# A change to a kernel

A Trainium2 kernel in raw Bass. Each change is traced through the code before it is run; then its result is given, and at the end why.

## The inputs

From the reference program:

~~~python
kernel_name = 'mk_prb_d1_jaxref_r8_0bf9f9'
~~~

The reference program's inputs, by name, type and shape:

~~~text
L0_attn_hidden_states: float32 [2, 1024, 512]
L0_attn_W_in: float32 [2048, 512]
L0_attn_conv_w: float32 [1024, 4]
L0_attn_conv_b: float32 [1024]
L0_attn_Wx: float32 [64, 1024]
L0_attn_dt_ln_w: float32 [32]
L0_attn_b_ln_w: float32 [16]
L0_attn_c_ln_w: float32 [16]
L0_attn_Wdt: float32 [1024, 32]
L0_attn_dt_bias: float32 [1024]
L0_attn_A: float32 [1024, 16]
L0_attn_D_param: float32 [1024]
L0_attn_W_out: float32 [512, 1024]
L0_ffn_qweight_gu: uint32 [64, 2752]
L0_ffn_qzeros_gu: uint32 [4, 344]
L0_ffn_scales_gu: float32 [4, 2752]
L0_ffn_g_idx_gu: int32 [512]
L0_ffn_qweight_down: uint32 [172, 512]
L0_ffn_qzeros_down: uint32 [10, 64]
L0_ffn_scales_down: float32 [10, 512]
L0_ffn_g_idx_down: int32 [1376]
~~~

## The kernel

This version passes the check below. Parts that the changes do not touch are left out, as marked.

~~~python
from contextlib import ExitStack
import concourse.bass as bass
from concourse import mybir
ALU = mybir.AluOpType
ACT = mybir.ActivationFunctionType
F32 = mybir.dt.float32
F32R = mybir.dt.float32r
U32 = mybir.dt.uint32
I32 = mybir.dt.int32
P = 128
T = 512
HID = 512
KT = HID // P
D = 1024
NC = D // P
N = 16
R = 32
# ... lines 18 to 29 left out
STEPS = NC * SPC
FIRST = 0
NA, NBR = 3, 3
# ... lines 33 to 35 left out
HEAD = 8
EXP_LEAD = 2
POOL_LAG = 3
SUM_LAG = 3
# ... lines 40 to 44 left out
EARLY = -10
DTZ_STEP = [13 * q - 4 for q in range(1, NC // 2)]
ROWS_STEP = 60
LOAD_X_STEP = 10
LN_STEP = 30
# ... lines 50 to 58 left out
def since(slots, s):
    return next(d for d in range(1, STEPS) if slots[s - d] == slots[s])
# ... lines 61 to 67 left out
def items(s):
    order = block_items(s)
# ... lines 70 to 72 left out
    order += [("xt", t) for t in at(XT_STEP, s)]
    order += [("u", c) for c in at(U_STEP, s)]
    if s == MS_STEP:
        order.append(("ms", 0))
    if s == DTZ0_STEP:
        order += [("dtz", 0), ("dtz", 1)]
    order += [("wout", c) for c in at(WOUT_STEP, s)]
    if s - STEPS >= EARLY:
        order += block_items(s - STEPS)
    return order
ITERATION = [*range(HEAD, STEPS), *range(HEAD)]
ALL_ITEMS = [x for s in ITERATION for x in items(s)]
AHEAD = {x for s in range(EARLY, HEAD) for x in block_items(s)} | {("wout", NC - 1)}
E_ORDER = [x for s in range(EARLY, STEPS) for x in block_items(s) if x[0] != "up"]
PSUM_ORDER = [x for x in ALL_ITEMS if x[0] not in ("down", "wout")]
RING_A = [x for x in ALL_ITEMS if x[0] in ("gate", "u", "wout")]
# ... lines 89 to 94 stand in the diff
UNIT |= {("g", j): 3 * NC + 2 * j for j in range(NF)}
UNIT |= {("up", j): 3 * NC + 2 * j + 1 for j in range(NF)}
UNIT |= {("down", j): 3 * NC + 2 * NF + j for j in range(NF)}
UNITS = len(UNIT)
KIND = {n: kind for kind, n in UNIT.items()}
VEC_LINKS = 110
ACT_LINKS = 4
def build(nc, x, W_in, conv_w, conv_b, Wx, dt_ln_w, b_ln_w, c_ln_w, Wdt, dt_bias, A, D_param, W_out,
          qw_gu, qz_gu, sc_gu, idx_gu, qw_d, qz_d, sc_d, idx_d, consts, out):
# ... lines 104 to 110 stand in the diff
    ctx = ExitStack()
    with ctx:
        def sb(name, shape, dt=F32):
            return ctx.enter_context(nc.sbuf_tensor(name, shape, dt))
        def sem(name):
            return ctx.enter_context(nc.semaphore(name))
        units = nc.dram_tensor("weight_units", [UNITS, P, 2 * T], F32, kind="Internal").ap()
        bc_dram = nc.dram_tensor("bc_rows", [2 * N, T], F32, kind="Internal").ap()
        bc_all = sb("bc_all", [P, 2 * N * T])
        B_bc = bc_all[:, 0:N * T].rearrange("p (n t) -> p n t", n=N)
        C_bc = bc_all[:, N * T:2 * N * T].rearrange("p (n t) -> p n t", n=N)
        ring_a = sb("ring_a", [P, NA, 2, T], F32R)
        ring_b = sb("ring_b", [P, NBR, 2, T], F32R)
        ssm = sb("ssm", [P, (NDA + NHB) * PAIR * T])
        dA = ssm[:, 0:NDA * PAIR * T].rearrange("p (b k t) -> p b k t", b=NDA, k=PAIR)
        hb = ssm[:, NDA * PAIR * T:].rearrange("p (b k t) -> p b k t", b=NHB, k=PAIR)
        xT = sb("xT", [P, 2, KT, T], F32R)
# ... lines 128 to 133 left out
        y_hl = sb("y_hl", [P, 2, T], F32R)
        u_raw = sb("u_raw", [P, NCV, T + HALO])
        conv = sb("conv", [P, NCV, T])
        e_cg = sb("e_cg", [P, T])
        sp_l = sb("sp_l", [P, 2, T])
        delta = sb("delta", [P, 4, T])
        du = sb("du", [P, 2, T])
        ud = sb("ud", [P, 2, T])
        xdn = sb("xdn", [P, T])
        WxT = sb("WxT", [P, NC, XP])
        WdtT = sb("WdtT", [P, D])
        A_sb = sb("A_sb", [P, NC, N])
        cst = sb("cst", [P, consts.shape[1]])
        ident = cst[:, 0:P]
        mean_m = cst[:, P:2 * P]
        row_col = cst[:, 2 * P:2 * P + 1]
# ... lines 150 to 156 stand in the diff
        dtb = sb("dtb", [P, NC])
        dpar = sb("dpar", [P, NC])
        lnw = sb("lnw", [P, 1])
        carry = sb("carry", [P, NC * N])
        halo = sb("halo", [P, NC, HALO])
        st6 = sb("st6", [P, KT, 6])
        mv = sb("mv", [P, KT, 2])
        rstd = sb("rstd", [P, KT])
        nmr = sb("nmr", [P, KT])
        ps = ctx.enter_context(nc.psum_tensor("ps", [P, 8, T], F32))
        acc = ps[:, 0:4, :]
        PB = [ps[:, 4, :], ps[:, 5, :]]
        Y = ps[:, 6, :]
        M = ps[:, 7, :]
        const_full = sem("const_full"); vec_full = sem("vec_full")
        zeroed = sem("zeroed")
# ... lines 173 to 187 left out
        bc_stored = sem("bc_stored")
# ... lines 189 to 197 left out
        cv_ready = sem("cv_ready"); ue_ready = sem("ue_ready"); u_ready = sem("u_ready")
        sq_ready = sem("sq_ready"); xdn_ready = sem("xdn_ready")
        rows_full = sem("rows_full"); rows_added = sem("rows_added"); rows_left = sem("rows_left")
# ... lines 201 to 210 left out
        def wait(eng, semaphore, count):
            if not (isinstance(count, int) and count <= 0):
                eng.wait_ge(semaphore, count)
        def iteration(i, kind):
            back = kind in AHEAD
            return (0, -1) if i is None else (i, -back)
        def psum_at(i, shift, kind):
            pos = PSUM_ORDER.index(kind)
            bank, size = pos % 2, len(PSUM_ORDER)
            per = len(range(bank, size, 2))
            prologue = len([k for k in range(PSUM_PRE, size) if k % 2 == bank])
            return (bank, size * i + (size * shift + size - PSUM_PRE + pos + 1),
                    per * i + (per * shift + prologue + pos // 2 + 1))
        def psum_use(i, kind):
            return psum_at(*iteration(i, kind), kind)
        def psum_free(eng, i, kind):
            bank, _, nth = psum_use(i, kind)
            wait(eng, p_read[bank], nth - 1)
        def fill(ring, pre, slots, i, shift, kind):
# ... lines 230 to 236 stand in the diff
                eng.wait_ge(a_full[slot], 16 * times)
                return ring_a, slot
            slot, times = fill(RING_B, B_PRE, NBR, *iteration(i, kind), kind)
            eng.wait_ge(b_full[slot], 16 * times)
            return ring_b, slot
        WORDS = 2 * F * KT
        win_tiles = [ssm[:, 0:NC * HID].rearrange("p (r h) -> p r h", r=NC), u]
        words = bc_all[:, 0:WORDS].bitcast(U32).rearrange("p (k f) -> p k f", k=KT)
        wout_nat = bc_all[:, WORDS:WORDS + HID // P * D].rearrange("p (f d) -> p f d", f=HID // P)
        dword_tiles = [u, wout_nat[:, 0:HID // P, 0:HID]]
        dwords = [dword_tiles[j // NC][:, j % NC, :].bitcast(U32) for j in range(NF)]
        didx = u_raw[:].rearrange("p b t -> p (b t)")[0:G_D, 0:F]
        sc_raw = ssm[0:G_GU, 0:2 * F]
        z_int = ssm[0:G_GU, 2 * F:4 * F].bitcast(U32)
        qz_raw = ssm[0:G_GU, 4 * F:4 * F + F // 4].bitcast(U32)
        gidx = ffn_e[0:G_GU, :]
# ... lines 253 to 272 left out
        def unit_view(tile, n):
            kind, k = KIND[n]
            if kind in ("g", "up") and width(k) < P:
                return tile.rearrange("p a (k f) -> p a k f", k=KT)[:, :, :, 0:width(k)]
# ... lines 277 to 281 left out
        def unit_used(sp, i, shift, kind):
            if kind[0] == "down":
                wait(sp, down_done, NF * i + (NF * shift + kind[1] + 1))
            elif kind == ("wout", NC - 1):
                wait(sp, wout_done, chunk_no(i, NC * shift + NC - 1))
            elif kind[0] == "wout":
                wait(sp, wout_done, chunk_no(i, NC * shift + kind[1]))
            else:
                wait(sp, p_full, psum_at(i, shift, kind)[1])
        def load_down_words(sp):
            full = F // P
            for r in range(8):
                for tile, lo, hi in ((dword_tiles[0], 0, NC), (dword_tiles[1], NC, full)):
                    sp.dma_start(tile[r:P:8, 0:hi - lo, :].bitcast(U32),
                                 qw_d[P // 8 * lo:P // 8 * hi, :].rearrange("(j w) f -> w j f", w=P // 8)
                                 ).then_inc(dwords_full, 16)
                sp.dma_start(dwords[full][r:F - full * P:8, :], qw_d[P // 8 * full:, :]).then_inc(dwords_full, 16)
        def out_project(pe, into_acc, i, c):
            _, slot = unit_slot(pe, i, ("wout", c % NC))
            pe.wait_ge(yl_ready, chunk_no(i, c))
            into_acc(ring_a, slot, P, y_hl, wout_done, last_of_block=c == -1)
        block = ctx.enter_context(nc.Block())
        @block.sync
        def _(sp):
            def load_x(m, block_no):
                for t in range(KT):
                    sp.dma_start(lnx[t], x_tok[block_no, t]).then_inc(ln_full, 16)
            win_v = W_in.rearrange("(r p) h -> p r h", p=P)
            sp.dma_start(cst[:], consts).then_inc(const_full, 16)
            sp.dma_start(win_tiles[0], win_v[:, 0:NC, :]).then_inc(win_full[0], 16)
            sp.dma_start(u[:], win_v[:, NC:2 * NC, :]).then_inc(win_full[1], 16)
            sp.dma_start(wout_nat, W_out.rearrange("(f p) d -> p f d", p=P)).then_inc(wout_full, 16)
            load_x(FIRST, 0)
            for n in range(UNITS):
                if n == NC:
                    sp.wait_ge(prep_mm, NC)
                    sp.dma_start(sc_raw, sc_gu).then_inc(scale_full, 16)
                    sp.dma_start(qz_raw, qz_gu).then_inc(scale_full, 16)
                    for r in range(8):
                        sp.dma_start(words[r:P:8, :, :],
                                     qw_gu.rearrange("(k w) f -> w k f", k=KT)).then_inc(words_full, 16)
                if n == DEQ + 1:
                    sp.wait_ge(prep_mm, DEQ)
                    load_down_words(sp)
                sp.wait_ge(prep_lo, n + 1)
                sp.dma_start(unit_dram(n), unit_view(stage[n % STAGES].bitcast(F32), n)).then_inc(stored[n % STAGES], 16)
            for k in range(STAGES):
                sp.wait_ge(stored[k], 16 * len(range(k, UNITS, STAGES)))
            def load(i, shift, kind):
                ring, pre, slots, tile, full = ((RING_A, A_PRE, NA, ring_a, a_full) if kind in RING_A
# ... lines 332 to 337 stand in the diff
                    unit_used(sp, i, shift - (before < 0), ring[before])
                sp.dma_start(unit_view(tile[:, pos % slots].bitcast(F32), n), unit_dram(n)).then_inc(
                    full[pos % slots], 16)
            for kind in ALL_ITEMS[ALL_ITEMS.index(("u", 0)):]:
                if kind in UNIT:
                    load(0, -1, kind)
            for kind in RING_A[-NA:]:
# ... lines 345 to 363 stand in the diff
                for k, (a, b) in enumerate(((0, 0), (0, 1), (1, 0))):
                    last = nc.tensor.matmul(psum, stat(a), mov(b), start=start and k == 0, stop=stop and k == 2,
                                            skip_group_check=True)
                return last
            pe.wait_ge(const_full, 16)
            pe.wait_ge(wsmall_full, 32)
            for c in range(NC):
                last = nc.tensor.transpose(ps[:, 4, c * XP:(c + 1) * XP], wx_nat[:, c * P:(c + 1) * P],
                                           ident[0:XP, 0:XP])
            for c in range(NC):
                last = nc.tensor.transpose(ps[0:R, 5 + c // 4, c % 4 * P:(c % 4 + 1) * P], wdt_nat[:, c, :], ident)
            last.then_inc(small_t, 1)
            for n in range(UNITS):
                kind, k = KIND[n]
                if n in (0, NC):
                    pe.wait_ge(win_full[n // NC], 16)
# ... lines 380 to 392 left out
                for f in range(KT):
# ... lines 394 to 396 left out
                    elif kind == "wout":
                        last = nc.tensor.transpose(bank, wout_nat[:, f, k * P:(k + 1) * P], ident)
                    elif kind in ("g", "up"):
# ... lines 400 to 413 left out
            def project(i, kind, bank, w):
                ring, slot = unit_slot(pe, i, kind)
                psum_free(pe, i, kind)
                for f in range(KT):
                    last = parts3(PB[bank][0:w, :], lambda a: ring[:, slot, a, f * P:f * P + w],
                                  lambda b: xT[:, b, f, :], f == 0, f == KT - 1)
                last.then_inc(p_full, 1)
            def into_acc(ring, slot, rows, hl, done, first=False, last_of_block=False):
                for t in range(KT):
                    last = parts3(acc[:, t, :], lambda a: hl[0:rows, a, t * P:(t + 1) * P],
                                  lambda b: ring[0:rows, slot, b, :], first, last_of_block)
                last.then_inc(done, 1)
            def transposes(i, t):
# ... lines 427 to 429 left out
                for f in range(KT):
                    last = nc.tensor.transpose(PB[bank][:, f * P:(f + 1) * P], lnx[t][:, f * P:(f + 1) * P], ident)
                last.then_inc(p_full, 1)
            def x_project(m, c):
                if c == 0:
                    wait(pe, xdn_ready, m)
                pe.wait_ge(u_ready, NC * m + (c + 1))
# ... lines 437 to 453 left out
            def state_sum(i, s):
                c, g = divmod(s, SPC)
                if PREADD[s]:
                    pe.wait_ge(pair_added, added_no(i, s))
                else:
                    pe.wait_ge(p_done, step_no(i, s))
                if g == 0:
                    pe.wait_ge(y_added, chunk_no(i, c - 1))
                pairs = 1 if PREADD[s] else PAIR
                for k in range(pairs):
                    last = nc.tensor.matmul(Y, ident, dA[:, DA_SLOT[s], k, :], start=(g == 0 and k == 0),
                                            stop=(g == SPC - 1 and k == pairs - 1), skip_group_check=True)
                last.then_inc(nsum_done, 1)
            def mlp(i, s):
                for kind in block_items(s):
                    bank, _, _ = psum_use(i, kind)
                    project(i, kind, bank, width(kind[1]) if kind[0] in ("g", "up") else P)
            def front(i, m, s):
                for t in at(XT_STEP, s):
                    if t == 0:
                        pe.wait_ge(ln_norm, m + 1)
                    transposes(i, t)
                for c in at(U_STEP, s):
                    if c == 0:
                        pe.wait_ge(xt_ready, KT * m + KT)
                    bank, _, _ = psum_use(i, ("u", c))
                    project(i, ("u", c), bank, P)
                for c in at(WX_STEP, s):
                    x_project(m, c)
                if s == MS_STEP:
                    mean_squares(i, m)
# ... lines 485 to 491 stand in the diff
                for k in (0, 1):
                    for q in at(DTZ_STEP, s - k):
                        delta_rows(i, 2 * q + 2 + k, None)
                for j in at(DOWN_STEP, s):
                    _, slot = unit_slot(pe, i, ("down", j))
                    pe.wait_ge(hl_ready, NF * i + (j + 1))
# ... lines 498 to 511 stand in the diff
                if s - STEPS >= EARLY:
# ... lines 513 to 523 stand in the diff
            def link(ins, i):
                links[i is not None] += 1
                ins.then_inc(act_link, 1)
                n = links[i is not None]
                act.wait_ge(act_link, n if i is None else ACT_LINKS * i + (links[0] + n))
            act.dma_start(wx_nat, Wx).then_inc(wsmall_full, 16)
            act.dma_start(wdt_nat, Wdt.rearrange("(c p) r -> p c r", p=P)).then_inc(wsmall_full, 16)
            act.dma_start(gidx.bitcast(I32), idx_gu.unsqueeze(0).broadcast_to([G_GU, HID])).then_inc(scale_full, 16)
            act.dma_start(didx.bitcast(I32), idx_d.unsqueeze(0).broadcast_to([G_D, F])).then_inc(dscale_full, 16)
            act.dma_start(dsc_raw, sc_d).then_inc(dscale_full, 16)
            act.dma_start(dqz_raw, qz_d).then_inc(dscale_full, 16)
            act.dma_start(cw[:], conv_w.rearrange("(c p) k -> p c k", p=P)).then_inc(vec_full, 16)
            for tile, vec in ((cb, conv_b), (dtb, dt_bias), (dpar, D_param)):
                act.dma_start(tile[:], vec.rearrange("(c p) -> p c", p=P),
                              allow_slow_non_contiguous=True).then_inc(vec_full, 16)
            act.dma_start(A_sb[:], A.rearrange("(c p) n -> p c n", p=P)).then_inc(vec_full, 16)
            for lo, hi, vec in ((0, R, dt_ln_w), (R, R + N, b_ln_w), (R + N, XP, c_ln_w)):
# ... lines 541 to 545 left out
            def layer_norm(m):
                act.wait_ge(ln_stats, m + 1)
                for t in range(KT):
# ... lines 549 to 566 left out
            act.sem_inc(rows_left, 16)
            def x_high(i, t):
                bank, full, _ = psum_use(i, ("xt", t))
                act.wait_ge(p_full, full)
                nc.scalar.copy(xT[:, 0, :, t * P:(t + 1) * P],
                               PB[bank].rearrange("p (k t) -> p k t", k=KT)).then_inc(xh_ready, 1)
            def u_evacuate(i, m, c):
                bank, full, _ = psum_use(i, ("u", c))
                act.wait_ge(p_full, full)
                if m is not FIRST or c >= NCV:
                    act.wait_ge(u_ready, NC * m + (c - NCV + 1))
# ... lines 578 to 580 left out
            def u_tanh(m, c):
                act.wait_ge(cv_ready, NC * m + (c + 1))
                if m is not FIRST or c >= 1:
                    act.wait_ge(u_ready, NC * m + c)
# ... lines 585 to 595 left out
            def store_bc(m):
                act.wait_ge(xdn_ready, m + 1)
                act.dma_start(bc_dram, xdn[R:XP, :]).then_inc(bc_stored, 16)
# ... lines 599 to 607 left out
            def softplus(i, q):
# ... lines 609 to 611 left out
                link(nc.scalar.activation(sp_l[:], sp_l[:], ACT.Exp, scale=-1.0), i)
                nc.scalar.activation(sp_l[:], sp_l[:], ACT.Ln, bias=1.0).then_inc(sp_ready, 1)
            def skip(i, c):
                act.wait_ge(yl_ready, chunk_no(i, c - 2))
                act.wait_ge(u_ready, NC * i + (c + 1))
                nc.scalar.activation(ud[:, c % 2, :], u[:, c % NC, :], ACT.Copy,
                                     scale=dpar[:, c % NC:c % NC + 1]).then_inc(ud_ready, 1)
            def y_high(i, c):
                act.wait_ge(y_gated, chunk_no(i, c))
                act.wait_ge(wout_done, chunk_no(i, c - 1))
                nc.scalar.copy(y_hl[:, 0, :], ud[:, c % 2, :]).then_inc(yh_ready, 1)
# ... lines 623 to 631 left out
            def rows_leave(i):
                for t in range(KT):
                    act.wait_ge(rows_added, KT * i + (t + 1))
                    act.dma_start(out_tok[loop_block[0], t], lnx[t]).then_inc(rows_left, 16)
# ... lines 636 to 644 left out
            def tanh_buffer_free(i, kind):
                pos = E_ORDER.index(kind)
                before, n = E_ORDER[pos - 1]
                if before == "g":
                    wait(act, h_ready, NF * i + (n + 1 - NF * (pos == 0)))
                else:
                    act.wait_ge(gate_ready, chunk_no(i, n - NC * (pos == 0)))
# ... lines 652 to 678 left out
            def front(i, m, s):
                for t in at(XT_STEP, s - 1):
                    x_high(i, t)
                for c in at(U_STEP, s - 1):
                    u_evacuate(i, m, c)
                for c in at(U_STEP, s - 3):
                    u_tanh(m, c)
                if s == MS_STEP:
                    squares(m)
                    root_mean(i, m)
                if s == DTZ0_STEP:
                    store_bc(m)
                if s == DTZ0_STEP + 1:
                    softplus_in(i, 0, NC // 2 * m, NC * m - 2)
                    softplus_in(i, 1, NC // 2 * m, NC * m - 2)
                    softplus(i, 0)
                if s == DTZ0_STEP + 2:
# ... lines 696 to 712 stand in the diff
                    for q in at(DTZ_STEP, s - 1 - k):
# ... lines 714 to 724 stand in the diff
            for k in range(STAGES):
                act.wait_ge(stored[k], 16 * len(range(k, UNITS, STAGES)))
            for s in range(XT_STEP[0], STEPS):
                front(None, FIRST, s)
                if s - STEPS >= EARLY:
                    mlp(0, s - STEPS)
            skip(0, 0)
            for s in range(EXP_LEAD):
                decay(0, s)
# ... lines 734 to 749 stand in the diff
                nc.gpsimd.memset(tile.bitcast(F32), 0.0).then_inc(zeroed, 1)
            def rsqrt_var(m):
                pool.wait_ge(ln_var, m + 1)
                nc.gpsimd.tensor_tensor(rstd[:], rstd[:], minus_half.broadcast_to([P, KT]),
                                        ALU.pow).then_inc(ln_pow, 1)
            rsqrt_var(FIRST)
            for n in range(DEQ, UNITS):
                pool.wait_ge(prep_hi, n + 1)
                nc.gpsimd.tensor_tensor(unit_view(stage[n % STAGES][:, 1:2, :], n),
                                        unit_view(w_deq[n % 2].rearrange("p (a t) -> p a t", a=1), n),
                                        unit_view(stage[n % STAGES][:, 0:1, :], n).bitcast(F32),
                                        ALU.subtract).then_inc(prep_lo, 1)
            pool.sem_inc(dbu_done, STEPS)
            pool.sem_inc(yl_ready, NC)
            def y_low(i, c):
                pool.wait_ge(yh_ready, chunk_no(i, c))
                nc.gpsimd.tensor_tensor(y_hl[:, 1, :], ud[:, c % 2, :], y_hl[:, 0, :].bitcast(F32),
                                        ALU.subtract).then_inc(yl_ready, 1)
            def mlp(i, s):
                for j in at(HIGH_STEP, s - 1):
                    w = width(j)
                    pool.wait_ge(hh_ready, NF * i + (j + 1))
                    nc.gpsimd.tensor_tensor(h_hl[0:w, 1, :], ffn_u[0:w, :], h_hl[0:w, 0, :].bitcast(F32),
                                            ALU.subtract).then_inc(hl_ready, 1)
            def pair_sum(i, s):
                if PREADD[s]:
# ... lines 776 to 782 stand in the diff
                if c == 0:
                    pool.wait_ge(bb_full[g], 16 * (i + 1))
                pool.wait_ge(p_done, step_no(i, s - since(HB_SLOT, s)))
                nc.gpsimd.tensor_tensor(hb[:, HB_SLOT[s], :, :], B_bc[:, g * PAIR:(g + 1) * PAIR, :],
                                        du[:, c % 2, :].unsqueeze(1).broadcast_to([P, PAIR, T]),
                                        ALU.mult).then_inc(dbu_done, 1)
                if not first or s >= POOL_LAG:
                    pair_sum(i, s - POOL_LAG)
# ... lines 791 to 809 stand in the diff
            def link(ins, i=None):
                links[i is not None] += 1
                ins.then_inc(vec_link, 1)
                n = links[i is not None]
                dve.wait_ge(vec_link, n if i is None else VEC_LINKS * i + (links[0] + n))
            def group_rows(idx, groups, tmp, pick_rows, n, parts):
                link(nc.vector.tensor_scalar(tmp, idx.bitcast(I32), 0.0, float(groups), ALU.is_lt, ALU.mult))
                link(nc.vector.tensor_tensor(tmp, tmp, idx.bitcast(I32), ALU.add))
                link(nc.vector.tensor_scalar(tmp, tmp, 0.0, float(groups - 1), ALU.max, ALU.min))
                for lo in range(parts):
                    link(nc.vector.tensor_scalar(pick_rows[LOW * lo:LOW * lo + groups, :], tmp,
                                                 row_col[0:groups, :], None, ALU.is_equal))
            def scale_rows(raw, zero_words, zeros, groups, parts, rows):
                zv = zeros.rearrange("g (w k) -> g w k", k=8)
                for k in range(8):
                    last = nc.vector.tensor_scalar(zv[:, :, k], zero_words, 4 * k, 15, ALU.logical_shift_right,
                                                   ALU.bitwise_and)
                link(last)
                nc.vector.tensor_scalar(rows[0:groups, :], zeros, 1.0, None, ALU.add)
                link(nc.vector.tensor_copy(parts[0:groups, :], raw))
# ... lines 830 to 832 left out
            link(nc.vector.tensor_copy(shift[:], row_col))
            link(nc.vector.tensor_scalar(shift[:], shift[:], 7, 2, ALU.bitwise_and, ALU.logical_shift_left))
# ... lines 835 to 839 left out
            def ln_statistics(i, m):
                dve.wait_ge(ln_full, 16 * KT * (m + 1))
                for t in range(KT):
                    last = nc.vector.bn_stats(st6[:, t, :], lnx[t])
                link(last, i)
                nc.vector.memset(rstd[:], 0.0)
                for t in range(KT):
                    last = nc.vector.bn_aggr(mv[:, t, :], st6[:, t, :])
                link(last, i)
# ... lines 849 to 859 left out
            link(nc.vector.tensor_scalar(cb[:], cb[:], 0.5, None, ALU.mult))
# ... lines 861 to 866 left out
            for n in range(DEQ, UNITS):
# ... lines 868 to 878 left out
                else:
# ... lines 880 to 883 left out
                    wi, Z, S, W = (t.rearrange("p (k f) -> p k f", k=KT)[:, :, 0:w] for t in
# ... lines 885 to 887 left out
                link(nc.vector.tensor_scalar(wi, src, shift[0:rows, :], 15, ALU.logical_shift_right,
                                             ALU.bitwise_and))
                dve.wait_ge(prep_mm, n + 1)
                link(nc.vector.tensor_tensor(wi.bitcast(F32), wi, Z, ALU.subtract))
# ... lines 892 to 904 left out
            dve.sem_inc(rows_added, KT)
            def x_low(i, t):
                bank, _, _ = psum_use(i, ("xt", t))
                m_count = (t + 1) if i is None else KT * i + (KT + t + 1)
                dve.wait_ge(xh_ready, m_count)
                nc.vector.tensor_tensor(xT[:, 1, :, t * P:(t + 1) * P],
                                        PB[bank].rearrange("p (k t) -> p k t", k=KT),
                                        xT[:, 0, :, t * P:(t + 1) * P].bitcast(F32), ALU.subtract
                                        ).then_inc(p_read[bank], 1)
                if t == KT - 1:
                    for b in range(2):
                        _, _, read = psum_use(i, ("xt", KT - 2 + b))
                        dve.wait_ge(p_read[psum_use(i, ("xt", KT - 2 + b))[0]], read)
                    dve.sem_inc(xt_ready, KT)
            def taps(i, m, c):
                bank, _, read = psum_use(i, ("u", c))
                dve.wait_ge(p_read[bank], read)
                link(nc.vector.tensor_scalar(u_raw[:, c % NCV, 0:HALO], halo[:, c, :],
                                             limit(lim0, m), limit(lim0 + nlim, m),
                                             ALU.min, ALU.max), i)
                nc.vector.tensor_copy(halo[:, c, :], u_raw[:, c % NCV, T:T + HALO])
                for k in range(TAPS - 1):
                    ins = nc.vector.scalar_tensor_tensor(conv[:, c % NCV, :], u_raw[:, c % NCV, k:k + T],
                                                         cw[:, c, k:k + 1], conv[:, c % NCV, :], ALU.mult, ALU.add)
                    if k < TAPS - 2:
                        link(ins, i)
                ins.then_inc(cv_ready, 1)
            def u_silu(i, m, c):
# ... lines 933 to 935 left out
                nc.vector.scalar_tensor_tensor(u[:, c, :], e_cg[:], 1.0, conv[:, c % NCV, :], ALU.add,
                                               ALU.mult).then_inc(u_ready, 1)
            def norm_rows(i, m):
                bank, _, read = psum_use(i, ("ms", 0))
                dve.wait_ge(p_read[bank], read)
                if m is not FIRST:
                    dve.wait_ge(bc_stored, 16 * m)
                link(nc.vector.reciprocal(sp_l[0:XP, 0, :], sp_l[0:XP, 0, :]), i)
# ... lines 944 to 949 left out
            def du_rows(c, chunks, pairs):
# ... lines 951 to 953 left out
                dve.wait_ge(u_ready, chunks + 1)
                nc.vector.tensor_tensor(du[:, c % 2, :], delta[:, c % 4, :], u[:, c, :],
                                        ALU.mult).then_inc(du_ready, 1)
            def keep_state(i, s):
                c, g = divmod(s % STEPS, SPC)
                dve.wait_ge(scan_done, step_no(i, s))
                n = c * N + g * PAIR
                return nc.vector.tensor_copy(carry[:, n:n + PAIR], hb[:, HB_SLOT[s], :, T - 1])
            def times_c(i, s):
                c, g = divmod(s, SPC)
                if c == 0:
                    dve.wait_ge(cb_full[g], 16 * (i + 1))
                nc.vector.tensor_tensor(dA[:, DA_SLOT[s], :, :], hb[:, HB_SLOT[s], :, :],
                                        C_bc[:, g * PAIR:(g + 1) * PAIR, :], ALU.mult).then_inc(p_done, 1)
            loop_block = [None]
            def mlp(i, s):
                for j in at(UP_STEP, s - 1):
# ... lines 971 to 974 left out
                    link(nc.vector.scalar_tensor_tensor(ffn_g[0:w, :], ffn_e[0:w, :], 1.0, ffn_g[0:w, :],
                                                        ALU.add, ALU.mult), loop_block[0])
# ... lines 977 to 990 left out
                if s == MS_STEP + 1:
                    norm_rows(i, m)
                if s == DTZ0_STEP + 2:
                    delta_pair(NC // 2 * m)
                if s == STEPS - 1:
                    du_rows(0, NC * m, NC // 2 * m)
            def add_rows(i):
                dve.wait_ge(rows_full, 16 * KT * i)
                dve.wait_ge(wout_done, chunk_no(i, -1))
                for t in range(KT):
                    nc.vector.tensor_tensor(lnx[t], acc[:, t, :], lnx[t], ALU.add).then_inc(rows_added, 1)
            def gated_y(i, c):
                dve.wait_ge(nsum_done, step_no(i, SPC * (c + 1) - 1))
                dve.wait_ge(ud_ready, chunk_no(i, c))
                dve.wait_ge(gate_ready, chunk_no(i, c))
                nc.vector.tensor_tensor(ud[:, c % 2, :], Y, ud[:, c % 2, :], ALU.add).then_inc(y_added, 1)
# ... lines 1007 to 1013 stand in the diff
                    states = carry[:, c * N:(c + 1) * N]
                    link(nc.vector.tensor_scalar(states, states, limit(lim0, i), limit(lim0 + nlim, i), ALU.min,
                                                 ALU.max), loop)
                if g == 3 and not (first and c == 0):
                    gated_y(i, c - 1)
                dve.wait_ge(exp_done, step_no(i, s))
                dve.wait_ge(dbu_done, step_no(i, s))
                before = not first or s >= 1
                for k in range(PAIR):
                    if k == 1 and before:
                        keep_state(i, s - 1).then_inc(vec_link, 1)
                        links[loop is not None] += 1
                        mark = links[loop is not None]
                    n = c * N + g * PAIR + k
                    last = nc.vector.tensor_tensor_scan(hb[:, HB_SLOT[s], k, :], dA[:, DA_SLOT[s], k, :],
                                                        hb[:, HB_SLOT[s], k, :], carry[:, n:n + 1],
                                                        ALU.mult, ALU.add)
                last.then_inc(scan_done, 1)
                if before:
                    dve.wait_ge(vec_link, mark if loop is None else VEC_LINKS * loop + (links[0] + mark))
                    times_c(i, s - 1)
                mlp(i, s)
                for q in at(DTZ_STEP, s - 4):
# ... lines 1037 to 1051 stand in the diff
                if s - STEPS >= EARLY:
# ... lines 1053 to 1059 stand in the diff
                    step(i, s)
# ... lines 1061 to 1066 stand in the diff
        "L0_ffn_g_idx_gu", "L0_ffn_qweight_down", "L0_ffn_qzeros_down", "L0_ffn_scales_down",
        "L0_ffn_g_idx_down"]
def constants(batch, length):
    import numpy as np
    per = length // T
    blocks = batch * per
# ... lines 1073 to 1079 stand in the diff
    return np.concatenate(cols, axis=1)
def kernel(**inputs):
    import concourse.bacc as bacc
    import numpy as np
    from concourse.bass_utils import run_bass_kernel_spmd
    nc = bacc.Bacc("TRN2", target_bir_lowering=False, num_devices=1, dynamic_dma_scratch_size=1024)
    arrays, args = {}, []
    for name in _INS:
        a = np.ascontiguousarray(inputs[name])
        arrays[name] = a
        args.append(nc.dram_tensor(name, a.shape, mybir.dt.from_np(a.dtype), kind="ExternalInput").ap())
    shape = arrays[_INS[0]].shape
    arrays["consts"] = constants(shape[0], shape[1])
    args.append(nc.dram_tensor("consts", arrays["consts"].shape, F32, kind="ExternalInput").ap())
    args.append(nc.dram_tensor("out", shape, F32, kind="ExternalOutput").ap())
    build(nc, *args)
    r = run_bass_kernel_spmd(nc, [arrays], core_ids=[0])
    return r.results[0]["out"]
~~~

## The check

Each version is built for the chip and then run in the instruction-level simulator with its race detector on. The run must end, and the outputs must be finite and agree with the reference within bounds. A version can fail by a data race, a semaphore race, a deadlock, NaN or inf, wrong values, a read of memory that it has not written, or a refusal by the build. The simulator fills memory that was never written with NaN and refuses most reads of bytes that still belong to an earlier tile.

## Change 1, to the kernel above

~~~diff
--- before.py
+++ after.py
@@ -89,6 +89,7 @@
 RING_B = [x for x in ALL_ITEMS if x[0] in ("g", "up", "down")]
 PSUM_PRE = PSUM_ORDER.index(("xt", 0))
 A_PRE, B_PRE = RING_A.index(("u", 0)), RING_B.index(("g", 0))
+FOR_NEXT = {x for x in ALL_ITEMS if x[0] == "u" or x in AHEAD and x[0] != "wout"}
 UNIT = {("u", c): c for c in range(NC)}
 UNIT |= {("gate", c): NC + c for c in range(NC)}
 UNIT |= {("wout", c): 2 * NC + c for c in range(NC)}
@@ -104,7 +105,8 @@
     tokens = x.shape[0] * x.shape[1]
     BLOCKS = tokens // T
     PER_SEQ = x.shape[1] // T
-    assert BLOCKS > 0
+    LAST = BLOCKS - 1
+    assert LAST > 0
     assert len(RING_A) % NA == 0 and len(RING_B) % NBR == 0 and len(set(ALL_ITEMS)) == len(ALL_ITEMS)
     x_tok = x.rearrange("b (k t p) h -> (b k) t p h", p=P, t=T // P)
     out_tok = out.rearrange("b (k t p) h -> (b k) t p h", p=P, t=T // P)
@@ -150,7 +152,7 @@
         minus_half = cst[:, 2 * P + 1:2 * P + 2]
         eps_rms = cst[:, 2 * P + 2:2 * P + 3]
         lim0 = 2 * P + 3
-        nlim = BLOCKS + 1
+        nlim = BLOCKS
         shift = sb("shift", [P, 1], U32)
         cw = sb("cw", [P, NC, TAPS])
         cb = sb("cb", [P, NC])
@@ -230,7 +232,9 @@
             pos = ring.index(kind)
             per = len(ring) // slots
             prologue = len([k for k in range(pre, len(ring)) if k % slots == pos % slots])
-            return pos % slots, per * i + (per * shift + prologue + pos // slots + 1)
+            left_out = (len([k for k in range(pos % slots, pos, slots) if ring[k] in FOR_NEXT])
+                        if isinstance(i, int) and i + shift == LAST else 0)
+            return pos % slots, per * i + (per * shift + prologue + pos // slots + 1 - left_out)
         def unit_slot(eng, i, kind):
             if kind in RING_A:
                 slot, times = fill(RING_A, A_PRE, NA, *iteration(i, kind), kind)
@@ -332,6 +336,8 @@
                                                 else (RING_B, B_PRE, NBR, ring_b, b_full))
                 pos, n = ring.index(kind), UNIT[kind]
                 before = pos - slots
+                while isinstance(i, int) and i + shift == LAST and before >= 0 and ring[before] in FOR_NEXT:
+                    before -= slots
                 if shift and ring[before][0] == "wout" and before >= pre:
                     sp.wait_ge(full[pos % slots], 16 * fill(ring, pre, slots, 0, -1, ring[before])[1])
                 elif not (shift and before < pre):
@@ -345,19 +351,24 @@
                 if kind[0] == "wout":
                     slot, times = fill(RING_A, A_PRE, NA, 0, -1, kind)
                     sp.wait_ge(a_full[slot], 16 * times)
-            with sp.Fori(0, BLOCKS) as i:
+            def iteration_loads(i, final=False):
                 for s in ITERATION:
                     if s == ROWS_STEP:
-                        sp.wait_ge(u_ready, NC * i + 2 * NC)
+                        if final:
+                            sp.wait_ge(rows_left, 16 * KT * i + 16)
+                        else:
+                            sp.wait_ge(u_ready, NC * i + 2 * NC)
                         for t in range(KT):
                             sp.dma_start(lnx[t], x_tok[i, t]).then_inc(rows_full, 16)
-                    if s == LOAD_X_STEP:
-                        following = sp.snap((i + 1) % BLOCKS)
+                    if s == LOAD_X_STEP and not final:
                         sp.wait_ge(rows_left, 16 * KT * i + 16)
-                        load_x(i + 1, following)
+                        load_x(i + 1, i + 1)
                     for kind in items(s):
-                        if kind in UNIT:
+                        if kind in UNIT and not (final and kind in FOR_NEXT):
                             load(i, 0, kind)
+            with sp.Fori(0, LAST) as i:
+                iteration_loads(i)
+            iteration_loads(LAST, True)
         @block.tensor
         def _(pe):
             def parts3(psum, stat, mov, start, stop):
@@ -485,7 +496,7 @@
                 if s == DTZ0_STEP:
                     delta_rows(i, 0, m)
                     delta_rows(i, 1, m)
-            def step(i, s, first=False):
+            def step(i, s, first=False, final=False):
                 if not first or s >= SUM_LAG:
                     state_sum(i, s - SUM_LAG)
                 mlp(i, s)
@@ -498,14 +509,14 @@
                     if j == 0:
                         pe.wait_ge(rows_added, KT * i + KT)
                     into_acc(ring_b, slot, width(j), h_hl, down_done, first=j == 0)
-                if s >= HEAD:
+                if s >= HEAD and not final:
                     front(i, i + 1, s)
                 for c in at(WOUT_STEP, s):
                     if c < NC - 1:
                         out_project(pe, into_acc, i, c)
                     elif not first:
                         out_project(pe, into_acc, i, -1)
-                if s - STEPS >= EARLY:
+                if s - STEPS >= EARLY and not final:
                     mlp(i + 1, s - STEPS)
             for s in range(XT_STEP[0], STEPS):
                 front(None, FIRST, s)
@@ -513,11 +524,16 @@
                     mlp(0, s - STEPS)
             for s in range(HEAD):
                 step(0, s, True)
-            with pe.Fori(0, BLOCKS) as i:
+            with pe.Fori(0, LAST) as i:
                 for s in range(HEAD, STEPS):
                     step(i, s)
                 for s in range(HEAD):
                     step(i + 1, s)
+            for s in range(HEAD, STEPS):
+                step(LAST, s, final=True)
+            for s in range(STEPS - SUM_LAG, STEPS):
+                state_sum(LAST, s)
+            out_project(pe, into_acc, BLOCKS, -1)
         @block.scalar
         def _(act):
             links = [0, 0, 0]
@@ -696,17 +712,17 @@
                     act.wait_ge(bc_stored, 16 * (m + 1))
                     rows(m, 0)
                     rows(m, 1)
-            def step(i, s, first=False):
+            def step(i, s, first=False, final=False):
                 c, g = divmod(s, SPC)
                 if s + 2 < SPC:
                     rows(i, s + 2)
                 if s + EXP_LEAD < STEPS:
                     decay(i, s + EXP_LEAD)
-                else:
+                elif not final:
                     decay(i + 1, s + EXP_LEAD - STEPS)
                 if g == 4 and not (first and c == 0):
                     y_high(i, c - 1)
-                if g == 6:
+                if g == 6 and not (final and c == NC - 1):
                     skip(i, c + 1)
                 mlp(i, s)
                 for k in (0, 1):
@@ -714,11 +730,11 @@
                         softplus_in(i, 2 * q + 2 + k, NC // 2 * i + (q + 1), NC * i + max(2 * q, 1))
                 for q in at(DTZ_STEP, s - 3):
                     softplus(i, q + 1)
-                if s == LN_STEP + 2:
+                if s == LN_STEP + 2 and not final:
                     layer_norm(i + 1)
-                if s >= HEAD:
+                if s >= HEAD and not final:
                     front(i, i + 1, s)
-                if s - STEPS >= EARLY:
+                if s - STEPS >= EARLY and not final:
                     mlp(i + 1, s - STEPS)
                 if s == HEAD - 1 and not first:
                     rows_leave(i)
@@ -734,16 +750,21 @@
             loop_block = [None]
             for s in range(HEAD):
                 step(0, s, True)
-            with act.Fori(0, BLOCKS) as i:
+            with act.Fori(0, LAST) as i:
                 links[1] = 0
                 loop_block[0] = i
                 for s in range(HEAD, STEPS):
                     step(i, s)
                 for s in range(HEAD):
                     step(i + 1, s)
+            assert links[1] == ACT_LINKS, links
+            links[1], loop_block[0] = 0, LAST
+            for s in range(HEAD, STEPS):
+                step(LAST, s, final=True)
+            y_high(BLOCKS, -1)
+            rows_leave(BLOCKS)
             act.wait_ge(rows_left, 16 * KT * BLOCKS + 16)
-            act.wait_ge(bc_stored, 16 * (BLOCKS + 1))
-            assert links[1] == ACT_LINKS, links
+            act.wait_ge(bc_stored, 16 * BLOCKS)
         @block.gpsimd
         def _(pool):
             for tile in (sc_parts, z_rows, pick, dsc_parts, dz_rows, dpick, WdtT[:], xdn[:], carry[:], halo[:]):
@@ -776,7 +797,7 @@
                     pool.wait_ge(p_done, step_no(i, s))
                     nc.gpsimd.tensor_tensor(dA[:, DA_SLOT[s], 0, :], dA[:, DA_SLOT[s], 0, :], dA[:, DA_SLOT[s], 1, :],
                                             ALU.add).then_inc(pair_added, 1)
-            def step(i, s, first=False):
+            def step(i, s, first=False, final=False):
                 c, g = divmod(s, SPC)
                 if g == 0:
                     pool.wait_ge(du_ready, NC * i + (c + 1))
@@ -791,19 +812,24 @@
                 if g == 5 and not (first and c == 0):
                     y_low(i, c - 1)
                 mlp(i, s)
-                if s == LN_STEP + 1:
+                if s == LN_STEP + 1 and not final:
                     rsqrt_var(i + 1)
-                if s - STEPS >= EARLY:
+                if s - STEPS >= EARLY and not final:
                     mlp(i + 1, s - STEPS)
             for s in range(EARLY, 0):
                 mlp(0, s)
             for s in range(HEAD):
                 step(0, s, True)
-            with pool.Fori(0, BLOCKS) as i:
+            with pool.Fori(0, LAST) as i:
                 for s in range(HEAD, STEPS):
                     step(i, s)
                 for s in range(HEAD):
                     step(i + 1, s)
+            for s in range(HEAD, STEPS):
+                step(LAST, s, final=True)
+            for s in range(STEPS - POOL_LAG, STEPS):
+                pair_sum(LAST, s)
+            y_low(BLOCKS, -1)
         @block.vector
         def _(dve):
             links = [0, 0]
@@ -1007,7 +1033,7 @@
                 dve.wait_ge(y_added, chunk_no(i, c))
                 nc.vector.tensor_tensor(ud[:, c % 2, :], ud[:, c % 2, :], gate[:, c % NGATE, :],
                                         ALU.mult).then_inc(y_gated, 1)
-            def step(i, s, first=False):
+            def step(i, s, first=False, final=False):
                 loop = None if first else loop_block[0]
                 c, g = divmod(s, SPC)
                 if g == 0:
@@ -1037,15 +1063,15 @@
                     delta_pair(NC // 2 * i + (q + 1), q + 1)
                 if g == 5 and c < NC - 1:
                     du_rows(c + 1, NC * i + (c + 1), NC // 2 * i + (c + 1) // 2)
-                if s == LN_STEP:
+                if s == LN_STEP and not final:
                     ln_statistics(i, i + 1)
-                if s == LN_STEP + 2:
+                if s == LN_STEP + 2 and not final:
                     ln_bias(i + 1)
                 if s == HEAD - 1 and not first:
                     add_rows(i)
-                if s >= HEAD:
+                if s >= HEAD and not final:
                     front(i, i + 1, s)
-                if s - STEPS >= EARLY:
+                if s - STEPS >= EARLY and not final:
                     mlp(i + 1, s - STEPS)
             for s in range(XT_STEP[0], STEPS):
                 front(None, FIRST, s)
@@ -1053,7 +1079,7 @@
                     mlp(0, s - STEPS)
             for s in range(HEAD):
                 step(0, s, True)
-            with dve.Fori(0, BLOCKS) as i:
+            with dve.Fori(0, LAST) as i:
                 links[1] = 0
                 loop_block[0] = i
                 for s in range(HEAD, STEPS):
@@ -1061,6 +1087,13 @@
                 for s in range(HEAD):
                     step(i + 1, s)
             assert links[1] == VEC_LINKS, links
+            links[1], loop_block[0] = 0, LAST
+            for s in range(HEAD, STEPS):
+                step(LAST, s, final=True)
+            link(keep_state(LAST, STEPS - 1), LAST)
+            times_c(LAST, STEPS - 1)
+            gated_y(BLOCKS, -1)
+            add_rows(BLOCKS)
 _INS = ["L0_attn_hidden_states", "L0_attn_W_in", "L0_attn_conv_w", "L0_attn_conv_b", "L0_attn_Wx",
         "L0_attn_dt_ln_w", "L0_attn_b_ln_w", "L0_attn_c_ln_w", "L0_attn_Wdt", "L0_attn_dt_bias", "L0_attn_A",
         "L0_attn_D_param", "L0_attn_W_out", "L0_ffn_qweight_gu", "L0_ffn_qzeros_gu", "L0_ffn_scales_gu",
@@ -1073,7 +1106,7 @@
     mean = np.zeros((P, P), np.float32)
     for lo, hi in ((0, R), (R, R + N), (R + N, XP)):
         mean[lo:hi, lo:hi] = 1.0 / (hi - lo)
-    limits = [0.0 if m % per == 0 else 3.0e38 for m in range(blocks + 1)]
+    limits = [0.0 if m % per == 0 else 3.0e38 for m in range(blocks)]
     cols = [np.eye(P, dtype=np.float32), mean, np.arange(P, dtype=np.float32)[:, None],
             np.full((P, 1), -0.5, np.float32), np.full((P, 1), EPS_RMS, np.float32)]
     cols += [np.tile(np.array([v], np.float32), (P, 1)) for v in limits + [-v for v in limits]]
~~~

### Trace

1. Hunks in order.
 - `FOR_NEXT`: the `u` units, plus `AHEAD` units other than `wout`.
 - `build`: `LAST = BLOCKS - 1`, `assert LAST > 0`; `nlim` drops to `BLOCKS` (columns of `cst`).
 - `fill`: subtracts `left_out` in the last iteration (`a_full`, `b_full`).
 - `load`: `before` steps back over units not loaded.
 - Sync: loop to `LAST`, then a peeled `iteration_loads(LAST, True)`; `lnx`, `rows_left`, `rows_full`; the snapped modulo is gone.
 - Tensor: peeled steps, three `state_sum`, one `out_project` (`Y`, `acc`, `wout_done`).
 - Scalar: peeled steps, `y_high`, `rows_leave`; `bc_stored` end count; the `ACT_LINKS` assert moves.
 - GpSimd: peeled steps, three `pair_sum`, `y_low`.
 - Vector: peeled steps, then `keep_state`, `times_c`, `gated_y`, `add_rows`.
 - `constants`: `blocks` limits instead of `blocks + 1`.

2. Constant columns. `limits` now holds `blocks` values and the array ends with `limits + [-v ...]`, so the negatives start at `lim0 + BLOCKS`, matching `lim0 + nlim`. The largest index used is m = LAST: from `front(i, i + 1, s)` and `step(i + 1, s)` with i = LAST-1, and from `step(LAST, s)`. Column LAST exists. Closed.

3. PSUM counts. `psum_at` is unchanged, yet the last iteration issues fewer projections. Does a later `p_full` count then become unreachable?
 The formula `size * i + (size * shift + size - PSUM_PRE + pos + 1)` counts a prologue of every item from `("xt", 0)` onward. That prologue runs only `front(None, ...)` and `mlp(0, s - STEPS)` before step 0, then the first HEAD steps. Everything at or after `PSUM_PRE` therefore belongs to the next block: xt, u, ms, dtz 0 and 1, and the early items.
 `xT` has one copy, so current-block projections must also precede its overwrite. The skipped items form the tail of the order, after every item still issued. With i = LAST, a kept item at pos 0 waits for `size*LAST + size - PSUM_PRE + 1`, exactly one after what the loop and prologue issued. The `p_read` count follows the same form. The suspicion closes on the `PSUM_PRE` prologue count.

4. Ring counts. In RING_A the `wout` loads are interleaved with the skipped `u` and early `gate` loads, so counts do shift there. `left_out` counts `FOR_NEXT` entries at positions `pos % slots, pos % slots + 3, ...` below pos, the skipped fills of that slot. If slot 1 holds positions 1, 4, 7 and 4 is skipped, position 7 waits for two fills beyond the earlier total: 7//3+1-1 = 2. Correct.
 - The guard `i + shift == LAST` must hold for every use of a unit loaded in the last iteration. Ordinary kinds use (LAST, 0). `("wout", NC - 1)` is in `AHEAD`, and `out_project(pe, into_acc, BLOCKS, -1)` gives (BLOCKS, -1), whose sum is LAST with both parts integers.
 - In the loop, i is not an int, so nothing is subtracted. Its largest AHEAD use is (i+1, -1), iteration LAST-1, where everything was loaded. The prologue pair (0, -1) sums to -1, never LAST.

5. Ring reuse. `before` is the nearest earlier entry of that slot actually loaded. If it becomes negative, `shift - (before < 0)` gives -1 and `ring[before]` names a unit of iteration LAST-1, which was loaded in full. If it stays nonnegative, it is a current gate, g, up, down or wout, whose `p_full`, `down_done` or `wout_done` occurs in the peeled steps. No wait names a skipped projection. Closed on the `while` line.

6. `lnx`. Final load: `sp.wait_ge(rows_left, 16 * KT * i + 16)` with i = LAST. The seed is 16 and `rows_leave(1)` through `rows_leave(LAST)` add 16*KT each, the last in loop trip LAST-1. The count is thus the complete sum of output DMAs that read `lnx`, and no later increment can come before it: `rows_leave(BLOCKS)` waits for `rows_added`, which follows this load. The Trainium skill's DMA page says the full increment means that the data has landed; waiting for the full total meets that.
 No `load_x` or normalisation writes `lnx` in the final part. `rows_full` then reaches 16*KT*BLOCKS, the count in `add_rows(BLOCKS)`.

7. Ordinary `load_x(i + 1, i + 1)`: i runs to LAST-1, so the DRAM index stays at most LAST. The modulo was needed only for the removed trip. The index is an expression on the loop variable rather than a raw register, so the stale-register danger does not apply. Its wait on `rows_left` is unchanged.

8. Vector tail. Is the last scan consumed once? In-loop steps do `keep_state(i, s - 1)` and `times_c(i, s - 1)`, so after s = 63 state 63 is pending. `keep_state(LAST, 63)` waits for `scan_done`; `link` gives it an increment and a wait; `times_c` then multiplies and raises `p_done`.
 Links: the loop emitted `VEC_LINKS` per trip, and the reset gives n from 1 with base `VEC_LINKS*LAST + links[0]`. Fewer links in the tail still count sequentially, since each link waits for its own running total. `mlp` uses `loop_block[0]`, now LAST.

9. GpSimd and Tensor tails. With lag 3, step 63 handled state 60, so `range(61, 64)` is the exact remainder on both engines. States 61, 62, 63 have g = 5, 6, 7 (SPC is 8, from N = 16 and pairs of two), so `Y` gets its `stop` on 63 and no new start. PREADD states wait for `pair_added`, others for `p_done`. Neither engine needs a later instruction of the other, so there is no cycle.

10. Final chunk. Vector `gated_y(BLOCKS, -1)` waits for `nsum_done` at step -1 of BLOCKS, equal to 63 of LAST, and for `ud_ready` of chunk 7, raised by `skip(LAST, 7)` at c = 6, g = 6. Only `skip` for the absent block is suppressed. Then `y_high(BLOCKS, -1)`, `y_low(BLOCKS, -1)`, `out_project(..., -1)` with `last_of_block` true, `add_rows(BLOCKS)`, `rows_leave(BLOCKS)`: each waits for the one before and uses `ud[:, 1]`, since -1 % 2 = 1 = 7 % 2. The store goes to `out_tok[LAST]`.

11. Scalar counts. `softplus` links in the final part are the three for DTZ_STEP 9, 22, 35 (at 12, 25, 38); base `ACT_LINKS*LAST + links[0]`, n = 1, 2, 3. `store_bc` runs once for FIRST and for m = 1 to LAST, so 16*BLOCKS is met exactly. `decay` beyond 63 is suppressed. The end wait on `rows_left`, 16*KT*BLOCKS + 16, covers every output DMA.

12. Skipped halves match: `ln_statistics`/`rsqrt_var`/`ln_bias`/`layer_norm`, `front`, and `mlp(i + 1, ...)` carry `not final` on each engine that has them. `du_rows(0, ...)` lives in `front` and its GpSimd reader belongs to the absent block. The block count is 2 * 1024 // 512 = 4, which satisfies the assert.

13. Weighing. No fault was met. The riskiest new access is the final `wout` traffic through the thinned ring A; it closes on `left_out` with the matching `while` in `load`. The remaining doubt lies in elided step tables. The forecast is that the version passes.

Verdict before the run: it passes the check (chance of passing: 89 in 100).

### Result

The version passed the check.

## Why change 1 passed

A near version failed with a data race:

~~~text
RaceCondition: Single-core race (core 0)
WRITE(conv) without proper synchronization with prior op READ(conv) that updates rows_left to 160, but this WRITE only waited on rows_left >= 144. Both are SDMA packets (numbered per (queue, engine) ring, over the whole run, in the order their producers registered them): prior is packets on HWDGE queue of Activation (qActDynamicHW) engines 0,1,2,3,4,5,6,7,8,9,10,11,12,13,14,15 (#90 on engine 0); current is packets on HWDGE queue of SP (qSPDynamicHW) engines 0,1,2,3,4,5,6,7,8,9,10,11,12,13,14,15 (#353 on engine 0): different DMA queues, and nothing but a waited semaphore orders packets across q [cut]
[cut]
~~~

From that version to this one:

~~~diff
--- before.py
+++ after.py
@@ -355,5 +355,8 @@
                 for s in ITERATION:
                     if s == ROWS_STEP:
-                        sp.wait_ge(u_ready, NC * i + (NC if final else 2 * NC))
+                        if final:
+                            sp.wait_ge(rows_left, 16 * KT * i + 16)
+                        else:
+                            sp.wait_ge(u_ready, NC * i + 2 * NC)
                         for t in range(KT):
                             sp.dma_start(lnx[t], x_tok[i, t]).then_inc(rows_full, 16)
~~~

The easiest place to break is the last refill of `lnx`. In a loop trip, the `LOAD_X_STEP` branch waits for `rows_left` before `load_x`, and `ROWS_STEP` comes later on the same sync program, so the output DMAs reading `lnx` have already been waited for. The peeled trip drops that branch and its wait. The version restores it with `sp.wait_ge(rows_left, 16 * KT * i + 16)`.

The near version waited there only on `u_ready`, at `NC * i + NC`. Its message reports a write to `conv` that had waited for `rows_left >= 144`, against an ACT-queue read that raises it to 160. With KT = 4, 144 is 64 × 2 + 16, the last loop trip's wait if LAST is 3. The first store of `rows_leave(3)` then makes 160, and the new wait asks for 64 × 3 + 16 = 208. The message does not name the loads; `lnx` lying in `conv` is a likely reading.

The deciding rule is in the message and the Trainium skill's DMA page: only a waited completion semaphore orders DMAs on different queues. Here 208 is the complete sum, since `rows_leave(BLOCKS)` must wait for `rows_added`, which needs this load.

On a chip. No chip run of this version is shown, and a pass in the simulator leaves that open.

The trace in hindsight. The forecast was right. Step 6 decided it, with the right semaphore, the full count and the reason why no later increment can fill it. One clause of step 10 is false: `gated_y`, `y_high` and `y_low` use `ud[:, 1]`, but `out_project` reads `y_hl`, and `add_rows` and `rows_leave` work on `lnx`; the chain of waits that step 10 gives does hold. Step 6 did not link the new wait to the one lost with `load_x`, nor consider that `lnx` may lie in `conv`, the tensor that the near version's message names; the vector engine's `add_rows(LAST)` follows its earlier `u_silu` work in program order, so the same wait likely covers that use too. Steps 3, 4 and 5 rest on left-out step tables, and step 9 takes PAIR and SPC from left-out lines. The pass settles the doubts of step 13 for the tested shape; the message's counts agree with its four blocks. Other block counts are not run.

To carry over. When a last iteration is peeled and a load is dropped from it, check whether the dropped branch's wait also protected a later DMA write to the same buffer, and wait there for the full count of the DMAs still reading it.
